# A change to a kernel

A Trainium2 kernel in raw Bass. Each change is traced through the code before it is run; then its result is given, and at the end why.

## The inputs

From the reference program:

~~~python
kernel_name = 'mk_seq_preln_d1_jaxref_r4_b75da5'
~~~

The reference program's inputs, by name, type and shape:

~~~text
L0_attn_x: float32 [4, 2048, 256]
L0_attn_Wq: float32 [256, 256]
L0_attn_bq: float32 [256]
L0_attn_Wk: float32 [256, 256]
L0_attn_bk: float32 [256]
L0_attn_Wv: float32 [256, 256]
L0_attn_bv: float32 [256]
L0_attn_Wo: float32 [256, 256]
L0_attn_bo: float32 [256]
L0_attn_prior_lambda: float32 []
L0_ffn_wqkv: float32 [2, 256, 1536]
L0_ffn_q_scale: float32 [2, 64]
L0_ffn_k_scale: float32 [2, 64]
L0_ffn_wo: float32 [2, 512, 256]
L0_ffn_ln_g: float32 [2, 256]
L0_ffn_ln_b: float32 [2, 256]
L0_ffn_w1: float32 [2, 256, 1364]
L0_ffn_b1: float32 [2, 1364]
L0_ffn_w2: float32 [2, 682, 256]
L0_ffn_b2: float32 [2, 256]
~~~

## The kernel

This version passes the check below. Parts that the changes do not touch are left out, as marked.

~~~python
from contextlib import ExitStack
import numpy as np
import concourse.bass as bass
from concourse import mybir
F32 = mybir.dt.float32
BF16 = mybir.dt.bfloat16
F32R = mybir.dt.float32r
ALU = mybir.AluOpType
ACT = mybir.ActivationFunctionType
X = mybir.AxisListType.X
NB, L, D = 4, 2048, 256
# ... lines 12 to 17 stand in the diff
WIDE0 = 512
QPART = [0, 1, 2, 0, 1, 0]
KPART = [0, 0, 0, 1, 1, 2]
class Queue:
    def __init__(self, eng):
        self.eng, self.seen = eng, {}
    def wait_ge(self, sem, value):
        if self.seen.get(sem, 0) < value:
            self.eng.wait_ge(sem, value)
            self.seen[sem] = value
class Count:
    def __init__(self, sem):
        self.sem, self.n = sem, 0
    def on(self, inst, by=1):
        inst.then_inc(self.sem, by)
        self.n += by
        return self.n
class Phase:
    def __init__(self, nc, tag):
        self.nc, self.tag, self.ctx, self.held = nc, tag, ExitStack(), []
    def sem(self, name):
        self.held.append(self.nc.alloc_semaphore(f"{self.tag}_{name}"))
        return self.held[-1]
# ... lines 41 to 44 left out
    def sems(self, name, n):
        return [self.sem(f"{name}{i}") for i in range(n)]
    def sb(self, name, shape, dt=F32):
        return self.ctx.enter_context(self.nc.sbuf_tensor(f"{self.tag}_{name}", shape, dt))
    def ps(self, name, shape, dt=F32):
        return self.ctx.enter_context(self.nc.psum_tensor(f"{self.tag}_{name}", shape, dt))
def prior():
    i, c = np.arange(32, dtype=np.float32)[:, None], np.arange(WIN, dtype=np.float32)[None, :]
    delta = np.abs(c - np.float32(BAND) - i)
    g = np.zeros_like(delta)
    for p, w, s in ((1.0, 0.8, 0.5), (30.0, 0.4, 2.0)):
        g = g + np.float32(w) * np.exp(-(delta - np.float32(p)) ** 2 / np.float32(2.0 * s * s))
# ... lines 57 to 71 left out
LEAD = W + 3
# ... lines 73 to 124 left out
def attention_tables(units):
# ... lines 126 to 148 left out
    for half in range(2):
# ... lines 150 to 162 left out
    after, todo, later = None, [], []
    for n in range(-LEAD, NS + 1):
        todo, later = later, []
        g1, qb = divmod(n + LEAD, W)
# ... lines 167 to 196 left out
def attention(nc, xs, x1, a):
    ph = Phase(nc, "a")
    sb = ph.sb
# ... lines 200 to 211 left out
    bias = {n: sb("b" + n, [128, 2]) for n in "qk"}
    brow = {n: sb("r" + n, [128, D]) for n in "vo"}
    ident = sb("ident", [128, 128])
    identb = sb("identb", [128, 128], BF16)
# ... lines 216 to 218 left out
    gw = sb("gw", [128, 512 + WIDE0 + 128])
# ... lines 220 to 222 left out
    junk = sb("junk", [128, 512], BF16)
# ... lines 224 to 226 left out
    nh = sb("nh", [128, 4])
# ... lines 228 to 231 left out
    mx = [sb(f"mx{i}", [128, W, 4]) for i in range(2)]
    nm, r1 = sb("nm", [128, W]), sb("r1", [128, W])
    pk = sb("pk", [128, 3, W], BF16)
    row = sb("row", [48, 128], BF16)
    rc = sb("rc", [128, 4, 4])
# ... lines 237 to 239 left out
    banks = [x[:, :] for x in bank] + [wide[i][:, c:c + 512] for i in range(2) for c in (0, 512)]
# ... lines 241 to 243 left out
    where = {c: k for k, c in enumerate(chunks)}
# ... lines 245 to 248 left out
    s_wide, s_exp = ph.sems("wide", 2), ph.sems("exp", 2)
# ... lines 250 to 252 left out
    s_ve, s_rstd, s_norm = ph.sem("ve"), ph.sem("rstd"), ph.sem("normed")
    s_pk, s_x1r, s_xs = ph.sem("pk"), ph.sem("x1_ready"), ph.sem("xs_normed")
    s_dve, s_setup, s_nh, s_ones = ph.sem("dve_step"), ph.sem("setup"), ph.sem("nh"), ph.sem("ones")
# ... lines 256 to 263 left out
    def tensor(eng):
# ... lines 265 to 272 left out
        def turned(what):
            _, b, j, half = what
# ... lines 275 to 286 left out
        def project(what):
            _, b, c, j, n = what
            bk, full = claim(what)
            src = hT_in(what, ("turned", b, j, 1))
# ... lines 291 to 293 left out
        def values(what):
            _, b, j, half = what
            bk, full = claim(what)
            src = hT_in(what, ("turned", b, j, 1))
# ... lines 298 to 311 left out
        def out_project(what):
            _, b, w0 = what
            bk, full = claim(what)
            src = hT_in(what, ("out_T", b, w0))
# ... lines 316 to 321 left out
        def pass1(n, c):
            g, qb = divmod(n + LEAD, W)
            if g < NB * HA:
# ... lines 325 to 327 left out
                eng.matmul(bk, qp[s][0:96, qb * 128:qb * 128 + 128], kp[s][0:96, c * 512:c * 512 + 512], start=True, stop=True).then_inc(full, 1)
        def pass2(n, u):
# ... lines 330 to 334 left out
            if n:
                pe.wait_ge(s_exp[u], n)
# ... lines 337 to 359 left out
        def pv(n):
# ... lines 361 to 366 left out
            for u in halves_of(n):
                pe.wait_ge(s_exp[u], n + 1)
# ... lines 369 to 374 left out
        def rows_T(what):
# ... lines 376 to 378 left out
            eng.transpose(bk.bitcast(BF16)[0:48, 0:128], pk[:, :, :].rearrange("p a b -> p (a b)"), identb[:, :]).then_inc(full, 1)
# ... lines 380 to 389 left out
        pe.wait_ge(s_nh, 2)
# ... lines 391 to 409 left out
    def scalar(eng):
# ... lines 411 to 415 left out
        def turned(what):
            half = what[3]
# ... lines 418 to 422 left out
        def out_T(what):
# ... lines 424 to 427 left out
            eng.activation(hT[ver[what] % 2][:, :, o:o + 256], banks[i].rearrange("p (c n) -> p c n", c=2), ACT.Copy).then_inc(s_free[i], 1)
        def project(what):
# ... lines 430 to 436 left out
            eng.activation(tmp[(m - 1) % 2][:, :], banks[i], ACT.Identity, bias=bias[n][:, c:c + 1]).then_inc(s_whole, 1)
            eng.activation(stage[(m - 1) % 2][:, 0, :], banks[i], ACT.Identity, bias=bias[n][:, c:c + 1]).then_inc(s_free[i], 1)
        def pass2(n, u):
            if 0 <= n < NS:
# ... lines 441 to 443 left out
                eng.activation(pr[(2 * n + u) % NP][:, :], wide[u][:, :], ACT.Exp, scale=0.25).then_inc(s_exp[u], 1)
# ... lines 445 to 464 left out
    def vector(eng):
# ... lines 466 to 468 left out
        def stats(what):
            _, b, j = what
            src = xc_of((b, "v", j))
# ... lines 472 to 478 left out
            eng.tensor_scalar(ve[:, :], mv[:, 4 * j:4 * j + 4, 1], EPS, None, ALU.add).then_inc(s_ve, 1)
        def normal(what):
            _, b, j, half = what
# ... lines 482 to 487 left out
            t.then_inc(s_norm, 1)
        def values(what):
            _, b, j, half = what
# ... lines 491 to 494 left out
            for w in range(2):
                t = eng.tensor_tensor(v[b % 2][:, 4 * j + 2 * half + w, :, 0:DA], banks[i][:, w * D:w * D + D].rearrange("p (h d) -> p h d", d=DA),
                                      brow["v"][:, :].rearrange("p (h d) -> p h d", d=DA), ALU.add)
            t.then_inc(s_free[i], 1)
        def out_project(what):
# ... lines 500 to 506 left out
            eng.tensor_tensor(x2, banks[i].rearrange("p (w d) -> p w d", d=D), x2, ALU.add).then_inc(s_free[i], 1)
            dve.wait_ge(s_free[i], k)
            eng.tensor_tensor(x2, x2, brow["o"][:, :].unsqueeze(1).to_broadcast([128, 2, D]), ALU.add).then_inc(s_x1r, 1)
# ... lines 510 to 517 left out
            eng.tensor_scalar(ve[:, 0:2], mv2[:, i0:i0 + 2, 1], EPS, None, ALU.add).then_inc(s_ve, 1)
        def second(what):
# ... lines 520 to 522 left out
            for w in range(2):
                t = eng.tensor_scalar(xs[:, b * W + w0 + w, :], xc_of(chunk(what))[:, i0 + w, :], mv2[:, i0 + w, 0:1], rs2[:, i0 + w:i0 + w + 1],
                                      ALU.subtract, ALU.mult)
            t.then_inc(s_xs, 1)
        def pass1(n, c):
            g, qb = divmod(n + LEAD, W)
            if g >= NB * HA:
                return
            i, k = slot["p1", g, qb, c]
            dve.wait_ge(s_full[i], k)
            o = 512 * c - 128 * qb
            if -512 - BAND < o < 128 + BAND:
# ... lines 535 to 541 stand in the diff
            if (qb, c) == (W - 1, 3):
                dve.wait_ge(s_free[i], k)
                dve.wait_ge(s_dve, step.on(eng.tensor_reduce(nm[:, :], mx[g % 2][:, :, :], X, ALU.max, negate=True)))
                if g:
                    i, k = slot["rows", g - 1]
                    dve.wait_ge(s_full[i], k)
                dve.wait_ge(s_dve, step.on(eng.tensor_copy(pk[:, 0, :], nm[:, :])))
                dve.wait_ge(s_dve, step.on(eng.tensor_tensor(r1[:, :], nm[:, :], pk[:, 0, :], ALU.subtract)))
                dve.wait_ge(s_dve, step.on(eng.tensor_copy(pk[:, 1, :], r1[:, :])))
                eng.tensor_tensor(pk[:, 2, :], r1[:, :], pk[:, 1, :], ALU.subtract).then_inc(s_pk, 1)
        def rows_T(what):
# ... lines 553 to 557 left out
            eng.tensor_copy(row[:, :], banks[i].bitcast(BF16)[0:48, 0:128]).then_inc(s_free[i], 1)
        def finish_T(what):
# ... lines 560 to 562 left out
            z = banks[i].rearrange("p (s j e) -> p s j e", s=4, j=4)
# ... lines 564 to 567 left out
            t = step.on(eng.reciprocal(rc[:, :, :], z[:, :, :, DA]))
# ... lines 569 to 572 left out
            eng.tensor_tensor(at[:, :, h * DA:h * DA + DA].rearrange("p (j s) d -> p s j d", s=4), z[:, :, :, 0:DA],
                              rc[:, :, :].unsqueeze(3).to_broadcast([128, 4, 4, DA]), ALU.mult).then_inc(s_free[i], 1)
# ... lines 575 to 579 left out
        for half in range(2):
            normal(("turned", 0, 0, half))
        dve.wait_ge(s_const, CONST)
        for j in range(4):
# ... lines 584 to 587 left out
            if j == 1:
                eng.tensor_copy(identb[:, :], ident[:, :])
                eng.tensor_copy(sel[:, :], self32[:, :]).then_inc(s_setup, 1)
                dve.wait_ge(s_dve, step.on(eng.tensor_scalar(lam4[:, :], lam[:, :], 4.0, None, ALU.mult)))
                eng.tensor_scalar(gw[:, :], gw[:, :], lam4[:, :], None, ALU.mult).then_inc(s_setup, 1)
                dve.wait_ge(s_dve, step.on(eng.tensor_scalar(gt[:, :], gt[:, :], lam4[0:96, :], None, ALU.mult)))
# ... lines 594 to 605 left out
        after = norm = None
# ... lines 607 to 636 left out
    def gpsimd(eng):
        pool = Queue(eng)
        n_ve = [0]
        def rstd(dst, n):
            n_ve[0] += 1
            pool.wait_ge(s_ve, n_ve[0])
            eng.tensor_tensor(dst, ve[:, 0:n], nh[:, 0:n], ALU.pow).then_inc(s_rstd, 1)
# ... lines 644 to 656 left out
        eng.memset(nh[:, :], -0.5).then_inc(s_nh, 1)
        for i in range(2):
            t = eng.memset(v[i][:, :, :, DA:DA + 1], 1.0)
        t.then_inc(s_nh, 1)
        pool.wait_ge(s_nh, 1)
# ... lines 662 to 668 left out
        after = None
# ... lines 670 to 684 left out
    def sync(eng):
        sp = Queue(eng)
# ... lines 687 to 691 left out
        def turned(what):
            _, b, j, half = what
            if half == 1:
                i, k = slot[what]
                if where[b, "v", j] + 2 < len(chunks):
                    sp.wait_ge(s_full[i], k)
                load(where[b, "v", j] + 2)
        def project(what):
            _, b, c, j, n = what
            m = count["proj"][what]
            sp.wait_ge(s_lo, m)
            eng.dma_start(parts[n][b, c, :, :, j * 512:j * 512 + 512].rearrange("t p n -> p t n"), stage[(m - 1) % 2][:, :, :]).then_inc(s_part[(m - 1) % 2], 16)
        def pack(g):
# ... lines 705 to 707 left out
            sp.wait_ge(s_part[0], 16 * ((m + 1) // 2))
            sp.wait_ge(s_part[1], 16 * (m // 2))
            if g > 2:
                sp.wait_ge(s_wide[1], (g - 2) * W)
            for n, dst, order in (("q", qp[s], QPART), ("k", kp[s], KPART)):
                for j, p in enumerate(order):
                    eng.dma_start(dst[16 * j:16 * j + 16, :], parts[n][b, h // 8, p, r0:r0 + 16, :]).then_inc(s_pack[s], 16)
        def rows_T(what):
# ... lines 716 to 718 left out
            sp.wait_ge(s_free[i], k)
            if g > 2:
                sp.wait_ge(s_wide[1], (g - 2) * W)
            for p in range(3):
                eng.dma_start(qp[s][96 + p:97 + p, :], row[16 * p:16 * p + 16, :]).then_inc(s_row[s], 16)
        def store(what):
            _, b, w0 = what
            n_xs[0] += 1
            if w0 % 4 == 2:
                k = where[b, "o", w0 // 4]
                sp.wait_ge(s_x1r, n_xs[0])
                eng.dma_start(x1[b, (w0 - 2) * 128:(w0 + 2) * 128, :].rearrange("(w p) d -> p w d", p=128), xc[k % 2][:, :, :]).then_inc(s_x1[k % 2], 16)
        def second(what):
            _, b, w0 = what
            if w0 % 4 == 2:
                k = where[b, "o", w0 // 4]
                n_st = sum(1 for c in chunks[:k + 1] if c[1] == "o" and where[c] % 2 == k % 2)
                if k + 2 < len(chunks):
                    sp.wait_ge(s_x1[k % 2], 16 * n_st)
                    sp.wait_ge(s_xs, b * 8 + w0 // 2 + 1)
# ... lines 739 to 743 left out
        for n in "qk":
            eng.dma_start(bias[n][:, :], a["b" + n]).then_inc(s_const, 16)
# ... lines 746 to 750 left out
        eng.dma_start(gw[:, :], a["wide"]).then_inc(s_const, 16)
        eng.dma_start(ident[:, :], a["ident"]).then_inc(s_const, 16)
# ... lines 753 to 759 left out
        after = norm = None
# ... lines 761 to 785 left out
        for s in range(2):
            sp.wait_ge(s_x1[s], 16 * sum(1 for c in chunks if c[1] == "o" and where[c] % 2 == s))
    with nc.Block() as block:
        block.tensor(tensor)
        block.scalar(scalar)
        block.vector(vector)
        block.gpsimd(gpsimd)
        block.sync(sync)
    ph.close()
HL, DL = 8, 64
NEG = -3.3895313892515355e38
FC, FW = 6, 114
ROUNDS = [(0, 112), (112, 15)]
PASSES = ((0, 0), (0, 1), (1, 0))
def rotary():
    half = np.arange(0, DL, 2, dtype=np.float32)
    inv = np.float32(1.0) / np.float32(10000.0) ** (half / np.float32(DL))
    t = np.arange(L, dtype=np.float32)
    f = t[:, None] * inv[None, :]
    f = np.concatenate([f, f], 1)
    base = (half + np.float32(0.4 * DL)) / np.float32(1.4 * DL)
    power = (t - np.float32(L // 2)) / np.float32(64.0)
    s = base[None, :] ** power[:, None]
    s = np.concatenate([s, s], 1)
    sign = np.concatenate([-np.ones(32), np.ones(32)]).astype(np.float32)
    cos, sin = np.cos(f), np.sin(f) * sign
    e = np.float32(8.0)
    q, k = np.stack([cos * s * e, sin * s * e], 1), np.stack([cos / s, sin / s], 1)
    return np.ascontiguousarray(np.stack([q, k], 1).astype(np.float32).reshape(W, 128, 2, 2, DL).transpose(1, 0, 2, 3, 4))
def causal():
    r, c = np.arange(128)[:, None], np.arange(128)[None, :]
    m = np.concatenate([np.where(c >= r, 0.0, NEG), np.where(c <= r, 0.0, NEG)], 1)
    return np.concatenate([m, m], 1).astype(np.float32)
SHIFT = 16 * 3
def shift_in(eng, xs, dst, sem, g):
    t = 4 * g
    up = xs[:, t:t + 4, 128:256]
    for p, n in ROUNDS:
        eng.dma_start(dst[p + 1:p + 1 + n, :, :], up[p:p + n, :, :]).then_inc(sem, 16)
    o = int(t % W == 0)
    eng.dma_start(dst[0:1, o:4, :], xs[127:128, t - 1 + o:t + 3, 128:256]).then_inc(sem, 16)
def local_layer(nc, xs, layer, a):
    ph = Phase(nc, f"l{layer}")
    sb = ph.sb
    wq = [sb(f"wqkv{i}", [128, 2, 3 * HL * DL], F32R) for i in range(2)]
# ... lines 831 to 838 stand in the diff
    qk = sb("qk", [128, 2, HL, DL])
    sq = sb("sq", [128, 2, HL, DL])
    t1 = [sb(f"t1{i}", [128, 2, HL, DL]) for i in range(2)]
    t2 = sb("t2", [128, 2, HL, DL])
    ss, ri = [sb(f"ss{i}", [128, 16]) for i in range(2)], [sb(f"ri{i}", [128, 16]) for i in range(2)]
    qT, kT = [sb(f"qT{k}", [128, 4, 128], F32R) for k in range(2)], [sb(f"kT{k}", [128, 4, 128], F32R) for k in range(2)]
    qs = [sb(f"qs{i}", [128, 2, 4, 128], F32R) for i in range(2)]
    kh, kl = (sb(n, [128, 2, 3, 4, 128], F32R) for n in ("kh", "kl"))
    v = [sb(f"v{i}", [128, HL * DL]) for i in range(5)]
    p = [sb(f"p{i}", [128, HL, 2, 128]) for i in range(2)]
# ... lines 849 to 854 stand in the diff
    R = [ph.ps(f"R{i}", [128, 512]) for i in range(2)]
    O = ph.ps("O", [128, 512])
    stage = [x[:, :, :, :].rearrange("p a h d -> p a (h d)") for x in (t1[0], t2)]
# ... lines 858 to 866 stand in the diff
    s_qs, s_ks = ph.sems("q_stacked", 2), ph.sems("k_stacked", 3)
    s_max, s_exp, s_rc, s_norm, s_half = (ph.sem(n) for n in ("max", "exp", "recip", "normed", "out_half"))
    s_pc, s_oh, s_ol, s_res = (ph.sem(n) for n in ("pT_copied", "o_hi", "o_lo", "res"))
    s_prod, s_sqr, s_ss, s_inv, s_rot, s_ready, s_table = (ph.sem(n) for n in ("products", "sq_summed", "ss", "inverse", "rotated", "ready", "table"))
    n_zero = sum(1 for g in range(NT // 4) if 4 * g % W == 0)
    def place(t, k):
        return 1 - k if t % W and t % 3 == 0 else k
    def pos(t, pair):
        return 4 * t + pair + 1
    def zero_rows(g):
        return sum(1 for k in range(g + 1) if 4 * k % W == 0)
    def tensor(eng):
        pe = Queue(eng)
        def x_T(t):
            g = t // 4
            src = [xs[:, t, 0:128], sh[g % 2][:, t % 4, :]]
            pe.wait_ge(s_ident, 16)
            pe.wait_ge(s_z, zero_rows(g))
            pe.wait_ge(s_sh[g % 2], SHIFT * (g // 2 + 1))
            if t:
                pe.wait_ge(s_v, t)
            for c in range(2):
                m = eng.transpose(G[0][:, c * 128:c * 128 + 128], src[c], ident[:, :])
            m.then_inc(s_xT, 1)
        def qkv(t, n):
# ... lines 892 to 900 left out
            for x, z in PASSES:
                for c in range(2):
                    m = eng.matmul(G[n % 2][:, :], hT[x][:, c * 128:c * 128 + 128], wq[z][:, c, n * 512:n * 512 + 512], start=i == 0, stop=i == 5)
                    i += 1
            m.then_inc(s_qkv, 1)
        def qk_T(t, n):
            pe.wait_ge(s_ready, t + 1)
            if n:
                pe.wait_ge(s_ql, t + 1)
            elif t:
                pe.wait_ge(s_kl, t)
            for i in range(4):
                m = eng.transpose(T[:, i * 128:i * 128 + 128], t1[t % 2][:, n, 2 * i:2 * i + 2, :].rearrange("p h d -> p (h d)"), ident[:, :])
            m.then_inc(s_qkT, 1)
# ... lines 915 to 926 stand in the diff
            step = slots[-1] - slots[0] or 1
            for x in (kh, kl):
# ... lines 929 to 935 stand in the diff
            pe.wait_ge(s_norm, pos(t, pair))
            if pos(t, pair) > 2:
                pe.wait_ge(s_pc, pos(t, pair) - 2)
            for h in range(2):
                for k in ([0, 1] if t % W else [1]):
                    m = eng.transpose(r[:, (2 * k + h) * 128:(2 * k + h) * 128 + 128], p[t % 2][:, 2 * pair + h, place(t, k), :], ident[:, :])
            m.then_inc(s_pT, 1)
        def pv(t, pair):
            w = t % W
            pe.wait_ge(s_pc, pos(t, pair))
# ... lines 946 to 948 left out
            for k in ([0, 1] if w else [1]):
                for h in range(2):
                    hh = 2 * pair + h
                    m = eng.matmul(O[64 * h:64 * h + 64, pair * 128:pair * 128 + 128], v[(t - 1 + k) % 5][:, hh * DL:hh * DL + DL], pT[pair][:, k, h, :],
                                   start=k == 0 or w == 0, stop=k == 1, skip_group_check=True)
            m.then_inc(s_pv, 1)
        def out(t):
# ... lines 956 to 960 left out
            for c in range(4):
                eng.matmul(G[1][:, :], oT[0][:, c * 128:c * 128 + 128], wo[:, c, :, :].rearrange("p z n -> p (z n)"),
                           start=c == 0, stop=True, skip_group_check=True)
            for c in range(4):
                m = eng.matmul(G[1][:, 0:D], oT[1][:, c * 128:c * 128 + 128], wo[:, c, 0, :], start=False, stop=True, skip_group_check=True)
            m.then_inc(s_out, 1)
        def on(f, t, *args):
            if 0 <= t < NT:
                f(t, *args)
# ... lines 970 to 988 left out
    def scalar(eng):
# ... lines 990 to 1006 left out
        def squares(t):
            act.wait_ge(s_qk, 2 * t + 2)
            act.wait_ge(s_mask, 1)
# ... lines 1010 to 1021 left out
        def sim(t, pair):
            w, s = t % W, S[pair % 2]
            z = s[:, :].rearrange("p (h k n) -> p h k n", h=2, k=2)
            act.wait_ge(s_max, pos(t, pair))
            if t > 1:
                act.wait_ge(s_pT, 4 * (t - 2) + pair + 1)
            for h in range(2):
# ... lines 1029 to 1035 stand in the diff
            act.wait_ge(s_pT, pos(t, pair))
            if t:
                act.wait_ge(s_pv, pos(t - 1, pair))
            eng.activation(pT[pair][:, :, :, :].rearrange("p k h n -> p (k h n)")[:, lo:512], R[pair % 2][:, lo:512], ACT.Copy).then_inc(s_pc, 1)
# ... lines 1040 to 1044 left out
        def on(f, t, *args):
            if 0 <= t < NT:
                f(t, *args)
# ... lines 1048 to 1071 left out
    def vector(eng):
        dve = Queue(eng)
        def x_lo(t):
            h = hT
            dve.wait_ge(s_xh, t + 1)
            eng.tensor_tensor(h[1][:, :], G[0][:, 0:256], h[0][:, :].bitcast(F32), ALU.subtract).then_inc(s_xl, 1)
# ... lines 1078 to 1084 stand in the diff
                dve.wait_ge(s_qkT, 2 * (t - 2) + 2)
            eng.tensor_tensor(t1[s][:, :, :, :], qk[:, :, :, :], tb[:, :, 0, :].unsqueeze(2).to_broadcast([128, 2, HL, DL]), ALU.mult)
        def rotate_half(t, i):
            tb = tab[t % 3]
            if t:
                dve.wait_ge(s_rot, t)
            m = eng.tensor_tensor(t2[:, :, :, 32 * i:32 * i + 32], qk[:, :, :, 32 - 32 * i:64 - 32 * i],
                                  tb[:, :, 1, 32 * i:32 * i + 32].unsqueeze(2).to_broadcast([128, 2, HL, 32]), ALU.mult)
            if i:
                m.then_inc(s_prod, 1)
        def lengths(t):
            s = t % 2
            dve.wait_ge(s_sq, t + 1)
            eng.tensor_reduce(ss[s][:, :], sq[:, :, :, :].rearrange("p a h d -> p (a h) d"), X, ALU.add).then_inc(s_sqr, 1)
            dve.wait_ge(s_sqr, t + 1)
            eng.tensor_scalar(ss[s][:, :], ss[s][:, :], 1e-24, None, ALU.max).then_inc(s_ss, 1)
        def scale(t):
            s = t % 2
            flat = t1[s][:, :, :, :].rearrange("p a h d -> p (a h) d")
            dve.wait_ge(s_rot, t + 1)
            dve.wait_ge(s_inv, t + 1)
            eng.tensor_tensor(flat, flat, ri[s][:, :].unsqueeze(2).to_broadcast([128, 16, DL]), ALU.mult).then_inc(s_ready, 1)
        def qk_lo(t, n):
            d, hi, lo = (kT, s_kh, s_kl) if n else (qT, s_qh, s_ql)
            dve.wait_ge(hi, t + 1)
            if t:
                if n:
                    dve.wait_ge(s_ks[(t - 1) % 3], 96 * ((t - 1) // 3 + 1))
                else:
                    dve.wait_ge(s_qs[(t - 1) % 2], 64 * ((t - 1) // 2 + 1))
            eng.tensor_tensor(d[1][:, :, :].rearrange("p a n -> p (a n)"), T[:, :], d[0][:, :, :].rearrange("p a n -> p (a n)").bitcast(F32),
                              ALU.subtract).then_inc(lo, 1)
        def sim(t, pair):
# ... lines 1118 to 1125 stand in the diff
            if t > 1:
                dve.wait_ge(s_norm, pos(t - 2, pair))
            eng.reciprocal(rc[t % 2][:, o:o + 2], sm[t % 2][:, o:o + 2]).then_inc(s_rc, 1)
        def o_lo(t):
            o = oT
            dve.wait_ge(s_oh, t + 1)
            eng.tensor_tensor(o[1][:, :], O[:, :], o[0][:, :].bitcast(F32), ALU.subtract).then_inc(s_ol, 1)
        def out(t):
            dve.wait_ge(s_out, t + 1)
            dve.wait_ge(s_sh[t // 4 % 2], SHIFT * (t // 8 + 1))
            if (t + 1) % W:
                g = (t + 1) // 4
                dve.wait_ge(s_sh[g % 2], SHIFT * (g // 2 + 1))
            eng.tensor_tensor(xs[:, t, :], G[1][:, 0:D], xs[:, t, :], ALU.add).then_inc(s_half, 1)
            dve.wait_ge(s_half, t + 1)
            eng.tensor_tensor(xs[:, t, :], G[1][:, D:2 * D], xs[:, t, :], ALU.add).then_inc(s_res, 1)
        def on(f, t, *args):
# ... lines 1143 to 1149 stand in the diff
            eng.tensor_tensor(wq[1][:, :, n * 512:n * 512 + 512], stage[n % 2], wq[0][:, :, n * 512:n * 512 + 512].bitcast(F32), ALU.subtract).then_inc(s_wql, 1)
        for h in range(2):
            m = eng.tensor_scalar(kl[64:128, h, :, :, :].rearrange("p s a n -> p (s a) n"),
                                  ident[64:128, :].unsqueeze(1).to_broadcast([64, 12, 128]), 0.0, None, ALU.mult)
        m.then_inc(s_kT0, 1)
        for n in range(NT + 4):
            if n == 0:
# ... lines 1157 to 1163 stand in the diff
            on(scale, n - 1)
            on(recip, n - 3, 3)
            on(o_lo, n - 4)
            on(rotate, n)
            on(qk_lo, n - 1, 0)
            on(rotate_half, n, 0)
            on(sim, n - 2, 0)
            on(rotate_half, n, 1)
            on(qk_lo, n - 1, 1)
            on(sim, n - 2, 1)
            on(lengths, n)
            on(recip, n - 2, 0)
            on(sim, n - 2, 2)
            on(out, n - 4)
            on(recip, n - 2, 1)
            on(x_lo, n + 1)
            on(sim, n - 2, 3)
            on(recip, n - 2, 2)
    def gpsimd(eng):
        pool = Queue(eng)
        def zero_row(g):
            if g < NT // 4 and 4 * g % W == 0:
                if g > 1:
                    pool.wait_ge(s_xT, 4 * (g - 2) + 4)
                eng.memset(sh[g % 2][0:1, 0, :], 0.0).then_inc(s_z, 1)
        def scale_table(t):
            pool.wait_ge(s_tab[t % 3], 16 * (t // 3 + 1))
            pool.wait_ge(s_cw, 48)
            eng.tensor_tensor(tab[t % 3][:, :, :, :], tab[t % 3][:, :, :, :], qsc[:, :, :, :], ALU.mult).then_inc(s_table, 1)
        def lengths(t):
            s = t % 2
            pool.wait_ge(s_prod, t + 1)
            eng.tensor_tensor(t1[s][:, :, :, :], t1[s][:, :, :, :], t2[:, :, :, :], ALU.add).then_inc(s_rot, 1)
            pool.wait_ge(s_ss, t + 1)
            eng.tensor_tensor(ri[s][:, :], ss[s][:, :], nh[:, :], ALU.pow).then_inc(s_inv, 1)
        def normalise(t, pair):
            w, o = t % W, 2 * pair
            z = p[t % 2][:, o:o + 2, :, :]
            z = z.rearrange("p h k n -> p h (k n)") if w else z[:, :, 1, :]
            pool.wait_ge(s_rc, pos(t, pair))
            eng.tensor_tensor(z, z, rc[t % 2][:, o:o + 2].unsqueeze(2).to_broadcast([128, 2, 256 if w else 128]), ALU.mult).then_inc(s_norm, 1)
        def on(f, t, *args):
            if 0 <= t < NT:
                f(t, *args)
        zero_row(0)
        eng.memset(nh[:, :], -0.5).then_inc(s_nh, 1)
        pool.wait_ge(s_nh, 1)
        scale_table(0)
        for n in range(NT + 4):
            if n % 4 == 0:
# ... lines 1214 to 1220 stand in the diff
        def load_wqkv(n):
            eng.dma_start(stage[n % 2], a["wqkv"][layer, :, n * 512:n * 512 + 512].rearrange("(c p) n -> p c n", p=128)).then_inc(s_cq[n % 2], 16)
# ... lines 1223 to 1229 stand in the diff
                sp.wait_ge(s_sim, 4 * (t - 2) + 4)
            for h in range(2):
                rows = slice(64 * h, 64 * h + 64)
                if n:
                    s = t % 3
                    for r in range(2):
                        eng.dma_start(kh[64 * r:64 * r + 64, h, s, :, :].bitcast(F32), kT[0][rows, :, :].bitcast(F32)).then_inc(s_ks[s], 16)
# ... lines 1237 to 1240 left out
        eng.dma_start(ident[:, :], a["ident"]).then_inc(s_ident, 16)
        shift_in(eng, xs, sh[0], s_sh[0], 0)
# ... lines 1243 to 1245 left out
        load_table(1)
        eng.dma_start(qsc[:, :, :, :].rearrange("p a b d -> p (a b d)"), a["qsc"][layer].partition_broadcast(128)).then_inc(s_cw, 16)
        eng.dma_start(mask32, a["causal"]).then_inc(s_cw, 16)
        eng.dma_start(wraw.rearrange("p (c n) -> p c n", n=D), a["lwo"][layer].rearrange("(c p) n -> p c n", p=128)).then_inc(s_cw, 16)
        sp.wait_ge(s_wql, 1)
        load_wqkv(2)
        for n in range(NT + 1):
            g = (n + 4) // 4
            if n % 4 == 0 and g < NT // 4:
                if g > 1:
                    sp.wait_ge(s_xT, 4 * (g - 2) + 4)
                shift_in(eng, xs, sh[g % 2], s_sh[g % 2], g)
# ... lines 1258 to 1263 stand in the diff
        block.tensor(tensor)
        block.scalar(scalar)
        block.vector(vector)
# ... lines 1267 to 1269 left out
def feed_forward(nc, xs, layer, last, x1, y, s_y, a):
    ph = Phase(nc, f"f{layer}")
    sb = ph.sb
# ... lines 1273 to 1278 left out
    ident = sb("ident", [128, 128])
    nh = sb("nh", [128, 4])
    sh = [sb(f"sh{i}", [128, 4, 128]) for i in range(3)]
# ... lines 1282 to 1293 left out
    s_sh, s_z, s_x = ph.sems("sh", 3), ph.sem("zero_row"), ph.sems("x", 2)
    s_ident, s_c1, s_cw, s_nh = ph.sem("ident"), ph.sem("c1"), ph.sem("cw"), ph.sem("nh")
    s_w1h, s_w1l, s_w2h, s_w2l = ph.sem("w1_hi"), ph.sem("w1_lo"), ph.sem("w2_hi"), ph.sem("w2_lo")
    s_bias, s_b1 = ph.sem("bias"), ph.sem("b1")
    s_st, s_ve, s_rs, s_norm, s_T, s_hh, s_hl = (ph.sem(n) for n in ("stats", "var", "rstd", "normed", "turned", "h_hi", "h_lo"))
    s_gate, s_val, s_gelu, s_uf, s_uh, s_ul = (ph.sem(n) for n in ("gate", "value", "gelu", "uf", "u_hi", "u_lo"))
    s_Y, s_add, s_res, s_all = (ph.sem(n) for n in ("Y", "Y_added", "res", "res_all"))
# ... lines 1301 to 1304 left out
    def tensor(eng):
        pe = Queue(eng)
        def turned(g, i):
            pe.wait_ge(s_ident, 16)
            pe.wait_ge(s_norm, 4 * g + i + 1)
# ... lines 1310 to 1357 left out
    def scalar(eng):
# ... lines 1359 to 1365 left out
        def hidden(g, j):
# ... lines 1367 to 1372 left out
            eng.activation(gg[j % 2][:, :], F[2 * (j % 2) + 1][0:FW, :], ACT.Gelu, bias=b1[:, FC + j:FC + j + 1]).then_inc(s_gelu, 1)
# ... lines 1374 to 1379 left out
        for c in range(2):
            eng.activation(w1[0][:, c, :], r1[:, c, :], ACT.Copy, scale=lg[:, c:c + 1]).then_inc(s_w1h, 1)
# ... lines 1382 to 1390 left out
    def vector(eng):
        dve = Queue(eng)
        def statistics(g, i):
# ... lines 1394 to 1397 left out
            dve.wait_ge(s_sh[g % 3], SHIFT * (g // 3 + 1))
            dve.wait_ge(s_z, zero_rows(g))
            eng.bn_stats(st[:, 1, :], sh[g % 3][:, i, :]).then_inc(s_st, 1)
            dve.wait_ge(s_st, 2 * t + 1)
            eng.bn_aggr(mv[s][:, i, :], st[:, :, :].rearrange("p a b -> p (a b)")).then_inc(s_st, 1)
            if i == 3:
                dve.wait_ge(s_st, 2 * t + 2)
                eng.tensor_scalar(ve[s][:, :, 0], mv[s][:, :, 1], EPS, None, ALU.add).then_inc(s_ve, 1)
        def normal(g, i):
# ... lines 1407 to 1412 left out
            n.then_inc(s_norm, 1)
# ... lines 1414 to 1417 left out
        def hidden(g, j):
# ... lines 1419 to 1422 left out
            eng.scalar_tensor_tensor(uf[j % 2][:, :], F[2 * (j % 2)][0:FW, :], b1[:, j:j + 1], gg[j % 2][:, :], ALU.add, ALU.mult).then_inc(s_uf, 1)
            dve.wait_ge(s_uh, k + 1)
            eng.tensor_tensor(d[1][:, :], uf[j % 2][:, :], d[0][:, :].bitcast(F32), ALU.subtract).then_inc(s_ul, 1)
        def out(g, i):
            t = 4 * g + i
            dve.wait_ge(s_Y, t + 1)
            dve.wait_ge(s_sh[g % 3], SHIFT * (g // 3 + 1))
            if (t + 1) % W:
                n = (t + 1) // 4
                dve.wait_ge(s_sh[n % 3], SHIFT * (n // 3 + 1))
            eng.tensor_tensor(xs[:, t, :], Y[i % 2][:, 0:D], xs[:, t, :], ALU.add).then_inc(s_add, 1)
            dve.wait_ge(s_add, t + 1)
            dve.wait_ge(s_cw, 32)
            eng.tensor_tensor(xs[:, t, :], xs[:, t, :], b2[:, :], ALU.add).then_inc(s_res, 1)
# ... lines 1437 to 1442 left out
        for c in range(2):
            dve.wait_ge(s_w1h, c + 1)
            eng.scalar_tensor_tensor(w1[1][:, c, :], r1[:, c, :], lg[:, c:c + 1], w1[0][:, c, :].bitcast(F32), ALU.mult, ALU.subtract).then_inc(s_w1l, 1)
        dve.wait_ge(s_bias, 1)
        eng.tensor_tensor(b1[:, :], F[3][0:FW, 0:2 * FC], b1[:, :], ALU.add).then_inc(s_b1, 1)
# ... lines 1448 to 1465 left out
    def gpsimd(eng):
        pool = Queue(eng)
        def zero_row(g):
            if g < NG and 4 * g % W == 0:
                if g > 2:
                    pool.wait_ge(s_norm, 4 * (g - 3) + 4)
                eng.memset(sh[g % 3][0:1, 0, :], 0.0).then_inc(s_z, 1)
        def rstd(g):
            s = g % 2
            pool.wait_ge(s_ve, g + 1)
            eng.tensor_tensor(rs[s][:, :, 0], ve[s][:, :, 0], nh[:, :], ALU.pow).then_inc(s_rs, 1)
# ... lines 1477 to 1492 left out
    def sync(eng):
        sp = Queue(eng)
# ... lines 1495 to 1529 left out
def program(nc, a, y):
    x1 = nc.dram_tensor("x1", [NB, L, D], F32, kind="Internal").ap()
    with nc.sbuf_tensor("xs", [128, NT, D], F32) as xs, nc.semaphore("stored") as s_y:
        attention(nc, xs, x1, a)
        for layer in range(2):
# ... lines 1535 to 1562 left out
~~~

## The check

Each version is built for the chip and then run in the instruction-level simulator with its race detector on. The run must end, and the outputs must be finite and agree with the reference within bounds. A version can fail by a data race, a semaphore race, a deadlock, NaN or inf, wrong values, a read of memory that it has not written, or a refusal by the build. The simulator fills memory that was never written with NaN and refuses most reads of bytes that still belong to an earlier tile. The race detector takes semaphore waits and drains, with what follows from them, as order. Queue order serves between TensorE's matmuls and transposes, except in the row-tile case below; on another engine it does not order a compute instruction's write after an earlier compute instruction's read, whatever the distance. It also counts as data races, when nothing orders them, two engines on one PSUM bank and 32-partition quadrant, reads included; two matmuls from different row tiles of one tiling mode into one bank and quadrant; and two Pool instructions in which different Q7 cores both read or both write the same 16 partitions, the cores being counted from each operand's start partition. A wait on an engine's compute instruction covers its earlier compute instructions. Most reads of SBUF or PSUM bytes last written under another tensor's name are refused, padding included.

## Change 1, to the kernel above

~~~diff
--- before.py
+++ after.py
@@ -12,6 +12,7 @@
 W = L // 128
 NT = NB * W
 EPS = 1e-5
+LOWEST = -3.4028234663852886e38
 HA, DA = 16, 16
 BAND = 59
 WIN = 32 + 2 * BAND
@@ -535,7 +536,7 @@
                 if junk_of:
                     dve.wait_ge(*junk_of.pop())
                 junk_of.append((s_free[i], k))
-                t = eng.tensor_tensor_reduce(junk[:, :], banks[i], gw[:, o + WIDE0:o + WIDE0 + 512], 1.0, 0.0, ALU.add, ALU.max, mx[g % 2][:, qb, c:c + 1])
+                t = eng.tensor_tensor_reduce(junk[:, :], banks[i], gw[:, o + WIDE0:o + WIDE0 + 512], 1.0, LOWEST, ALU.add, ALU.max, mx[g % 2][:, qb, c:c + 1])
             else:
                 t = eng.tensor_reduce(mx[g % 2][:, qb, c:c + 1], banks[i], X, ALU.max)
             t.then_inc(s_free[i], 1)
@@ -831,8 +832,8 @@
     wo = sb("wo", [128, 4, 2, D], F32R)
     tab = [sb(f"tab{i}", [128, 2, 2, DL]) for i in range(3)]
     qsc = sb("qsc", [128, 2, 2, DL])
-    ident, identb = sb("ident", [128, 128]), sb("identb", [128, 128], BF16)
-    mask = [sb(f"mask{i}", [128, 2, 2, 128], BF16) for i in range(2)]
+    ident = sb("ident", [128, 128])
+    mask = [sb(f"mask{i}", [128, 256], BF16) for i in range(2)]
     nh = sb("nh", [128, 16])
     sh = [sb(f"sh{i}", [128, 4, 128]) for i in range(2)]
     hT = [sb(f"hT{k}", [128, 256], F32R) for k in range(2)]
@@ -849,6 +850,7 @@
     nm, sm, rc = ([sb(f"{n}{i}", [128, HL]) for i in range(2)] for n in ("nm", "sm", "rc"))
     pT = [sb(f"pT{i}", [128, 2, 2, 128]) for i in range(4)]
     oT = [sb(f"oT{k}", [128, 512], F32R) for k in range(2)]
+    scaled = nc.dram_tensor(f"scaled{layer}", [W, 128, 2, 2, DL], F32, kind="Internal").ap()
     G = [ph.ps(f"G{i}", [128, 512]) for i in range(2)]
     T = ph.ps("T", [128, 512])
     S = [ph.ps(f"S{i}", [128, 512]) for i in range(2)]
@@ -858,9 +860,9 @@
     mask32, wraw = sq[:, 0, :, :].rearrange("p h d -> p (h d)"), t1[1][:, :, :, :].rearrange("p a h d -> p (a h d)")
     wraw_c = wraw.rearrange("p (c n) -> p c n", n=D)
     s_ident, s_cq, s_cw = ph.sem("ident"), ph.sems("cq", 2), ph.sem("cw")
-    s_sh, s_z, s_tab = ph.sems("sh", 2), ph.sem("zero_row"), ph.sems("tab", 3)
+    s_sh, s_z, s_tab, s_kept = ph.sems("sh", 2), ph.sem("zero_row"), ph.sems("tab", 3), ph.sem("tables_kept")
     s_wqh, s_wql, s_woh, s_wol = ph.sem("wq_hi"), ph.sem("wq_lo"), ph.sem("wo_hi"), ph.sem("wo_lo")
-    s_mask, s_kT0, s_idb, s_nh = ph.sem("mask"), ph.sem("kT_zero"), ph.sem("identb"), ph.sem("nh")
+    s_mask, s_kT0, s_nh = ph.sem("mask"), ph.sem("kT_zero"), ph.sem("nh")
     s_xT, s_qkv, s_qkT, s_sim, s_pT, s_pv, s_out = (ph.sem(n) for n in ("xT", "qkv", "qkT", "sim", "pT", "pv", "out"))
     s_xh, s_xl, s_qk, s_v, s_sq = (ph.sem(n) for n in ("x_hi", "x_lo", "qk", "v", "squares"))
     s_qh, s_ql, s_kh, s_kl = (ph.sem(n) for n in ("q_hi", "q_lo", "k_hi", "k_lo"))
@@ -915,12 +917,9 @@
         def sim(t, pair):
             w, s = t % W, S[pair % 2]
             z = s[:, :].rearrange("p (h k n) -> p h k n", h=2, k=2)
-            pe.wait_ge(s_idb, 1)
             pe.wait_ge(s_kT0, 1)
-            pe.wait_ge(s_mask, 1)
             if pos(t, pair) > 2:
                 pe.wait_ge(s_exp, pos(t, pair) - 2)
-            eng.matmul(s[:, :], identb[:, :], mask[place(t, 0)][:, :, :, :].rearrange("p h k n -> p (h k n)"), start=True, stop=False, skip_group_check=True)
             pe.wait_ge(s_qs[t % 2], 64 * (t // 2 + 1))
             pe.wait_ge(s_ks[t % 3], 96 * (t // 3 + 1))
             slots = [t % 3] if not w else [0, 2] if t % 3 == 0 else [t % 3 - 1, t % 3]
@@ -929,7 +928,7 @@
                 for h in range(2):
                     m = eng.matmul(z[:, h, 0:2, :] if w else z[:, h, 1, :], qs[t % 2][:, h, pair, :],
                                    x[:, h, slots[0]:slots[-1] + 1:step, pair, :] if w else x[:, h, slots[0], pair, :],
-                                   start=False, stop=True, skip_group_check=True)
+                                   start=x is kh and h == 0, stop=True, skip_group_check=True)
             m.then_inc(s_sim, 1)
         def p_T(t, pair):
             r = R[pair % 2]
@@ -1029,7 +1028,7 @@
                 hh = 2 * pair + h
                 dst = p[t % 2][:, hh, :, :].rearrange("p k n -> p (k n)") if w else p[t % 2][:, hh, 1, :]
                 src = s[:, h * 256:h * 256 + 256] if w else z[:, h, 1, :]
-                y = eng.activation(dst, src, ACT.Exp, bias=nm[t % 2][:, hh:hh + 1], accum_out=sm[t % 2][:, hh:hh + 1])
+                y = eng.activation(dst, src, ACT.Exp, scale=-1.0, bias=nm[t % 2][:, hh:hh + 1], accum_out=sm[t % 2][:, hh:hh + 1])
             y.then_inc(s_exp, 1)
         def p_T(t, pair):
             lo = 0 if t % W else 256
@@ -1078,7 +1077,10 @@
         def rotate(t):
             s, tb = t % 2, tab[t % 3]
             dve.wait_ge(s_qk, 2 * t + 2)
-            dve.wait_ge(s_table, t + 1)
+            if t < W:
+                dve.wait_ge(s_table, t + 1)
+            else:
+                dve.wait_ge(s_tab[t % 3], 16 * (t // 3 + 1))
             dve.wait_ge(s_wql, 3)
             dve.wait_ge(s_wol, 1)
             if t > 1:
@@ -1118,8 +1120,12 @@
             w, s = t % W, S[pair % 2]
             z = s[:, :].rearrange("p (h k n) -> p h k n", h=2, k=2)
             dve.wait_ge(s_sim, pos(t, pair))
-            eng.tensor_reduce(nm[t % 2][:, 2 * pair:2 * pair + 2], s[:, :].rearrange("p (h k) -> p h k", h=2) if w else z[:, :, 1, :],
-                              X, ALU.max, negate=True).then_inc(s_max, 1)
+            for h in range(2):
+                hh = 2 * pair + h
+                y = s[:, h * 256:h * 256 + 256] if w else z[:, h, 1, :]
+                m = eng.tensor_tensor_reduce(y, y, mask[place(t, 0)][:, :] if w else mask[0][:, 128:256], -1.0, -LOWEST,
+                                             ALU.add, ALU.min, nm[t % 2][:, hh:hh + 1])
+            m.then_inc(s_max, 1)
         def recip(t, pair):
             o = 2 * pair
             dve.wait_ge(s_exp, pos(t, pair))
@@ -1143,7 +1149,6 @@
             if 0 <= t < NT:
                 f(t, *args)
         dve.wait_ge(s_ident, 16)
-        eng.tensor_copy(identb[:, :], ident[:, :]).then_inc(s_idb, 1)
         x_lo(0)
         for n in range(3):
             dve.wait_ge(s_wqh, n + 1)
@@ -1157,7 +1162,7 @@
                 dve.wait_ge(s_cw, 48)
                 for i in range(2):
                     for k in range(2):
-                        m = eng.tensor_copy(mask[i][:, :, k, :], mask32.rearrange("p (h k n) -> p h k n", h=2, k=2)[:, :, k ^ i, :])
+                        m = eng.tensor_copy(mask[i][:, 128 * k:128 * k + 128], mask32[:, 128 * (k ^ i):128 * (k ^ i) + 128])
                 m.then_inc(s_mask, 1)
                 dve.wait_ge(s_woh, 1)
                 eng.tensor_tensor(wo[:, :, 1, :], wraw_c, wo[:, :, 0, :].bitcast(F32), ALU.subtract).then_inc(s_wol, 1)
@@ -1214,7 +1219,8 @@
                 zero_row((n + 4) // 4)
             for pair in range(4):
                 on(normalise, n - 3, pair)
-            on(scale_table, n + 1)
+            if n + 1 < W:
+                scale_table(n + 1)
             on(lengths, n)
     def sync(eng):
         sp = Queue(eng)
@@ -1223,7 +1229,13 @@
         def load_table(t):
             if t > 2:
                 sp.wait_ge(s_prod, t - 2)
-            eng.dma_start(tab[t % 3][:, :, :, :], a["rotary"][:, t % W, :, :, :]).then_inc(s_tab[t % 3], 16)
+                sp.wait_ge(s_kept, 16 * min(t - 2, W))
+            if t == W:
+                sp.wait_ge(s_kept, 16 * W)
+            eng.dma_start(tab[t % 3][:, :, :, :], a["rotary"][:, t, :, :, :] if t < W else scaled[t % W, :, :, :, :]).then_inc(s_tab[t % 3], 16)
+        def keep_table(t):
+            sp.wait_ge(s_table, t + 1)
+            eng.dma_start(scaled[t, :, :, :, :], tab[t % 3][:, :, :, :]).then_inc(s_kept, 16)
         def stack(t, n):
             sp.wait_ge(s_kl if n else s_ql, t + 1)
             if t > 1:
@@ -1258,6 +1270,8 @@
             if n:
                 stack(n - 1, 0)
                 stack(n - 1, 1)
+            if n < W:
+                keep_table(n)
             if n + 2 < NT:
                 load_table(n + 2)
     with nc.Block() as block:
~~~

### Trace

1. The hunks, in order.
 - `LOWEST` is a new constant, -FLT_MAX.
 - Attention `pass1`: the seed of `tensor_tensor_reduce` goes from 0.0 to `LOWEST`.
 - Local layer: `identb` is gone, and `mask` shrinks from [128,2,2,128] to [128,256] bf16.
 - New DRAM tensor `scaled{layer}`, [W,128,2,2,DL].
 - New semaphore `s_kept`; `s_idb` is gone.
 - PE `sim`: the mask matmul and the waits on `s_idb` and `s_mask` go; `start` becomes `x is kh and h == 0`.
 - ACT `sim`: `scale=-1.0`.
 - DVE `rotate`: waits on `s_table` for t < W, otherwise on `s_tab`.
 - DVE `sim`: two in-place `tensor_tensor_reduce` on bank S replace one `tensor_reduce`.
 - DVE setup: the identity copy goes, and the mask copies are reshaped.
 - Pool: `scale_table` runs only for tiles 0..15.
 - SP: `load_table` gains waits on `s_kept`; `keep_table` is new.

2. Attention seed. The reduction was max(0, values) and is now the true maximum. `LOWEST` is finite in fp32, and `mx` feeds the later max over four chunks. The operands are unchanged. This closes.

3. PE accumulation in S. At w != 0 the order is kh h=0 (columns 0..255, start), kh h=1 (columns 256..511, no start), then kl h=0 and kl h=1. Does kh h=1 add onto stale data? The Trainium skill (PSUM) states that `first_mm` clears the written bits of the whole 2 KiB bank in the written quadrants, so kh h=1 finds clear bits and overwrites, and kl then adds. At w == 0 the columns are 128..255 and 384..511, with the same sequence. Closed by `start=x is kh and h == 0`.

4. DVE in place on S. `y` is fp32 PSUM as input and output, and the mask is bf16 in SBUF, so there is one PSUM tensor input and a 4-byte write, both legal. If the scale multiplies the sum, the result is -(z+mask), the minimum from FLT_MAX is -max, and ACT computes exp(-y + nm) = exp(z + mask - max). Masked entries are near 3.39e38, finite, and give exp 0. The printed lines do not show the builder's scale semantics beyond the 1.0 use; this remains a small doubt.

5. Bank order. DVE waits `s_sim` at pos(t,pair). ACT waits `s_max` at pos(t,pair), incremented by the h=1 instruction, which covers h=0. PE reuses the bank after `s_exp` at pos-2. Thus PE, DVE, ACT, PE is a chain. `nm[t%2]` was read by exp of tile t-2, and the `s_exp` wait before `s_sim` covers that. Closed.

6. Mask contents. i=0 gives [previous, current] and i=1 the swap, matching `place(t,0)`; at t=3 the slots are [0,2] with the current block first, and `mask[1]` has the current block first. At w=0 `mask[0][:,128:256]` is the current block. Does DVE read its own mask write without an order? ACT `squares` waits `s_mask` 1, and DVE `lengths(0)` waits `s_sq` 1 at n=0, before `sim(0,0)` at n=2. The increment inside `squares` is left out, but `s_sq` belongs to it by name. Closed on that chain.

7. Tables, writer and reader. For t < 16 Pool scales `tab[t%3]` in place and increments `s_table`; SP waits `s_table` t+1 and copies it to `scaled[t]`. For t >= 16 DVE waits `s_tab[t%3]` at 16*(t//3+1); t=16 gives slot 1, 96, which is the sixth load of that slot (1, 4, 7, 10, 13, 16). Counts agree.

8. `s_kept` on the first trips. SP n=0: `keep_table(0)` issues, then `load_table(2)` with no wait on `s_kept`. n=1: the stacks, `keep_table(1)` issues, then `load_table(3)` runs `sp.wait_ge(s_kept, 16 * min(t - 2, W))` = 16. It must protect `tab[0]`, which keep(0) reads and load(3) overwrites. Is keep(0) known complete before keep(1) is issued? SP waits there on `s_ql`, `s_kl` and `s_table`, and none of those depends on keep(0). So two DMAs can be in flight on one semaphore, holding 32 possible increments, and the wait asks for 16.
 The Trainium skill (DMA) states that when two DMAs in flight share one semaphore, the later one's early engine increments can fill the count, and that completion is not FIFO per issuing engine. So this wait can be met by increments of keep(1) while keep(0) is still reading `tab[0]`. The suspicion stands: different increments can meet the wait.

9. Middle trips. n=7: keeps 0..7 are issued and `load_table(9)` asks for 112, while 128 are possible. The last earlier wait, at n=6, was for 96, so keep(6) and keep(7) may both be in flight. The same fault recurs on each trip. Other DMA streams such as `s_tab` (3), `s_sh` (2), `s_qs` (2) and `s_ks` (3) use one semaphore per slot; `s_kept` has only one.

10. The turn to stored tables. `load_table(16)` is called at n=14 through `load_table(n + 2)`. By then `keep_table` has run for 0..14, 15 copies, and `s_kept` reaches at most 240. `if t == W: sp.wait_ge(s_kept, 16 * W)` asks for 256. keep(15) comes at n=15 on this same SP queue, behind the wait. Can anything else increment `s_kept`? Only `keep_table` does. SP therefore stops for ever, no further stacks come, and PE, DVE, ACT and Pool starve. This is a second fault, certain on every schedule that reaches n=14.

11. Remaining places. `scaled` is private per layer, so no name is shared. `mask32` lives in `sq`, and ACT's `s_mask` wait still guards its reuse after PE lost its own wait. Removing `s_idb` costs PE nothing, since `x_T` waits `s_ident`. These close.

12. Weighing. There are two faults, both in the `s_kept` protocol. The hang at n=14 needs no particular timing. The ambiguous wait at n=1 precedes it by thirteen trips; it is a matter of missing order, not of timing, so a detector that follows order can report it in the first layer before SP reaches `load_table(16)`. If that detector does not count DMAs of one queue as unordered, the deadlock is what appears. The forecast is a semaphore race on `s_kept`, with the deadlock as a close second.

Verdict before the run: it fails with a semaphore race (chance of passing: 2 in 100).

### Result

The version failed with a semaphore race.

~~~text
SemaphoreRace: SP (I-57753) waits for semaphore $111 l0_tables_kept >= 16, which can be met by SP (I-57735) (incremented it to 16) and also by SP (I-57750) (incremented it to 32): on hardware the wait may pass after either.
~~~

## Trying a fix

Step 8 found it: waiter I-57753 is `load_table(3)`, asking `l0_tables_kept` for 16; I-57735 is `keep_table(0)`, reaching 16, and I-57750 `keep_table(1)`, reaching 32. A repair needs one semaphore per table slot and must also drop step 10's impossible wait for 256 or issue all 16 copies before it.

~~~diff
--- before.py
+++ after.py
@@ -861,5 +861,5 @@
     wraw_c = wraw.rearrange("p (c n) -> p c n", n=D)
     s_ident, s_cq, s_cw = ph.sem("ident"), ph.sems("cq", 2), ph.sem("cw")
-    s_sh, s_z, s_tab, s_kept = ph.sems("sh", 2), ph.sem("zero_row"), ph.sems("tab", 3), ph.sem("tables_kept")
+    s_sh, s_z, s_tab, s_kept = ph.sems("sh", 2), ph.sem("zero_row"), ph.sems("tab", 3), ph.sems("tables_kept", 3)
     s_wqh, s_wql, s_woh, s_wol = ph.sem("wq_hi"), ph.sem("wq_lo"), ph.sem("wo_hi"), ph.sem("wo_lo")
     s_mask, s_kT0, s_nh = ph.sem("mask"), ph.sem("kT_zero"), ph.sem("nh")
@@ -1230,11 +1230,10 @@
             if t > 2:
                 sp.wait_ge(s_prod, t - 2)
-                sp.wait_ge(s_kept, 16 * min(t - 2, W))
-            if t == W:
-                sp.wait_ge(s_kept, 16 * W)
+            if 2 < t < W + 3:
+                sp.wait_ge(s_kept[t % 3], 16 * (t // 3))
             eng.dma_start(tab[t % 3][:, :, :, :], a["rotary"][:, t, :, :, :] if t < W else scaled[t % W, :, :, :, :]).then_inc(s_tab[t % 3], 16)
         def keep_table(t):
             sp.wait_ge(s_table, t + 1)
-            eng.dma_start(scaled[t, :, :, :, :], tab[t % 3][:, :, :, :]).then_inc(s_kept, 16)
+            eng.dma_start(scaled[t, :, :, :, :], tab[t % 3][:, :, :, :]).then_inc(s_kept[t % 3], 16)
         def stack(t, n):
             sp.wait_ge(s_kl if n else s_ql, t + 1)
~~~

Before `load_table(t)`, slot t % 3 has received exactly t // 3 copies, and the slot's next copy is issued after the wait. Loads 16, 17 and 18 ask for 80, 80 and 96, all attainable; later loads need none. Copy j is awaited at load j + 3, before load j + 16 reads it back. Two more semaphores are taken. The remaining risk is a hidden second fault, chiefly the scale semantics of the in-place reduction. Chance of passing: 87 in 100.

The patched version passed the check.

The run confirms that the patched version, which was not run on a chip, has no race, hang or wrong value in the simulator. The patch cures the fault and gives up no part of the change. "A repair needs one semaphore per table slot" is too strong: one semaphore also serves if each copy is awaited before the next. "Exactly t // 3 copies" holds up to t = 18; at 19, slot 1 has five, not six. No hunk was tested alone.

## Why change 1 failed

The rule comes from the message and the Trainium skill on DMA: two DMAs in flight on one semaphore can fill the count before the earlier has finished. Before the change no DMA read `tab`, so `s_prod` alone guarded its reload.

The wait at `load_table(3)` could pass on a chip while `tab[0]` is still being copied. Within one ring a later write comes after an earlier read, but nothing is ordered across engines. So wrong rows could reach `scaled` where the copy's read and the reload's write of the same bytes are not in one ring. Apart from that, the wait for 256 would hang a chip in the first layer, before any stored table is read back.

The trace in hindsight. The forecast was right, and step 8 decided it. Step 10's arithmetic holds on recount (15 copies, 240 against 256), but no run showed the hang, because the race was reported first; that settles step 12's doubt about whether the checker treats copies issued on one queue as unordered. Step 4's doubt is answered for the simulator: the patched version keeps the scale of -1.0 and its outputs agree with the reference. Step 6 rested on a left-out increment of `s_sq`; no race was reported there.

To carry over. When a change adds a stream of DMAs counted on one semaphore, list which copies can be in flight at each wait, and require that every increment which the wait does not count is ordered after the wait or after the increments that it counts. Also check that the copies needed by a wait on the same queue are issued before it.
